# Landing semaphores for the last gather pair: two half-group waits on two ring slots, in place of per-tile waits

A Trainium2 kernel in raw Bass, reviewed for correctness before it was run.

## The reference

~~~python
import numpy as np
import jax
import jax.numpy as jnp
def _softmax(x, axis=-1):
    return jax.nn.softmax(x, axis=axis)
def _gelu(x):
    return jax.nn.gelu(x, approximate=True)
def _silu(x):
    return jax.nn.silu(x)
def _sigmoid(x):
    return jax.nn.sigmoid(x)
def _layernorm(x, axis=-1, eps=1e-05):
    m = jnp.mean(x, axis=axis, keepdims=True)
    v = jnp.var(x, axis=axis, keepdims=True)
    return (x - m) / jnp.sqrt(v + eps)
def _scatter_add(tgt, idx, src, axis=0):
    return tgt.at[idx].add(src)
def _segment_sum(src, seg, n):
    return jax.ops.segment_sum(src, seg, n)
kernel_name = 'mk_gnn_resnorm_d2_gnn_r8_9bbbae'
def setup_inputs(seed: int=0):
    np.random.seed(seed)
    _w = jnp.asarray
    def _rec_inputs():
        import jax
        import jax.numpy as jnp
        _gk = jax.random.key(seed)
        x = -0.0003713 + 1 * jax.random.normal(jax.random.fold_in(_gk, 1), (12500, 128), jnp.float32)
        _s = jax.random.randint(jax.random.fold_in(_gk, 2), (100000,), 0, 12500, jnp.int32)
        _d = jax.random.randint(jax.random.fold_in(_gk, 3), (100000,), 0, 12500, jnp.int32)
        _loop = jnp.arange(12500, dtype=jnp.int32)
        src = jnp.concatenate([_s, _d, _loop])
        dst = jnp.concatenate([_d, _s, _loop])
        _o = jnp.argsort(dst, stable=True)
        src = src[_o]
        dst = dst[_o]
        edge_type_8 = jax.random.randint(jax.random.fold_in(_gk, 13), (212500,), 0, 8, jnp.int32)
        return (x, src, dst, edge_type_8)
    x, src, dst, edge_type_8 = _rec_inputs()
    def _L0_gnn_setup():
        import jax, jax.numpy as jnp
        import numpy as np
        N_ENT = 12500
        def _rgcn_layer(x, W, SW, b, src, dst, rel):
            xt = jnp.einsum('nd,rde->rne', x, W)
            msg = xt[rel, src]
            agg = jax.ops.segment_sum(msg, dst, num_segments=x.shape[0])
            return jax.nn.relu(agg + x @ SW + b)
        key = jax.random.key(seed)
        ks = jax.random.split(key, 8)
        d, R, E = (128, 8, 75000)
        scale = 1.0 / np.sqrt(d)
        return {'entity_emb': jax.random.normal(ks[0], (N_ENT, d), dtype=jnp.float32), 'w1': jax.random.normal(ks[1], (R, d, d), dtype=jnp.float32) * scale, 'sl1': jax.random.normal(ks[2], (d, d), dtype=jnp.float32) * scale, 'b1': jnp.zeros((d,), dtype=jnp.float32), 'w2': jax.random.normal(ks[3], (R, d, d), dtype=jnp.float32) * scale, 'sl2': jax.random.normal(ks[4], (d, d), dtype=jnp.float32) * scale, 'b2': jnp.zeros((d,), dtype=jnp.float32), 'edge_index': jax.random.randint(ks[5], (2, E), 0, N_ENT, dtype=jnp.int64), 'edge_type': jax.random.randint(ks[6], (E,), 0, R, dtype=jnp.int64)}
    _L0_gnn_all = _L0_gnn_setup()
    _L0_gnn_in = {k: v for k, v in _L0_gnn_all.items() if k in ('w1', 'sl1', 'b1', 'w2', 'sl2', 'b2')}
    del _L0_gnn_all
    def _L1_gnn_setup():
        import jax, jax.numpy as jnp
        import numpy as np
        N_NODES = 12500
        N_EDGES = 400000
        D_IN = 128
        D_HID = 128
        D_OUT = 128
        key = jax.random.key(seed)
        ks = jax.random.split(key, 7)
        x = jax.random.normal(ks[0], (N_NODES, D_IN), dtype=jnp.float32)
        src = jax.random.randint(ks[1], (N_EDGES,), 0, N_NODES, dtype=jnp.int32)
        dst = jax.random.randint(ks[2], (N_EDGES,), 0, N_NODES, dtype=jnp.int32)
        W1 = jax.random.normal(ks[3], (D_IN, D_HID), dtype=jnp.float32) * D_IN ** (-0.5)
        b1 = jax.random.normal(ks[4], (D_HID,), dtype=jnp.float32) * 0.01
        W2 = jax.random.normal(ks[5], (D_HID, D_OUT), dtype=jnp.float32) * D_HID ** (-0.5)
        b2 = jax.random.normal(ks[6], (D_OUT,), dtype=jnp.float32) * 0.01
        return {'x': x, 'src': src, 'dst': dst, 'W1': W1, 'b1': b1, 'W2': W2, 'b2': b2}
    _L1_gnn_all = _L1_gnn_setup()
    _L1_gnn_in = {k: v for k, v in _L1_gnn_all.items() if k in ('W1', 'b1', 'W2', 'b2')}
    del _L1_gnn_all
    return {'x': x, 'src': src, 'dst': dst, 'edge_type_8': edge_type_8, 'L0_gnn_w1': _L0_gnn_in['w1'], 'L0_gnn_sl1': _L0_gnn_in['sl1'], 'L0_gnn_b1': _L0_gnn_in['b1'], 'L0_gnn_w2': _L0_gnn_in['w2'], 'L0_gnn_sl2': _L0_gnn_in['sl2'], 'L0_gnn_b2': _L0_gnn_in['b2'], 'L1_gnn_W1': _L1_gnn_in['W1'], 'L1_gnn_b1': _L1_gnn_in['b1'], 'L1_gnn_W2': _L1_gnn_in['W2'], 'L1_gnn_b2': _L1_gnn_in['b2']}
def reference(x, src, dst, edge_type_8, L0_gnn_w1, L0_gnn_sl1, L0_gnn_b1, L0_gnn_w2, L0_gnn_sl2, L0_gnn_b2, L1_gnn_W1, L1_gnn_b1, L1_gnn_W2, L1_gnn_b2):
    import jax
    import jax.numpy as jnp
    def _L0_gnn_ref(entity_emb, w1, sl1, b1, w2, sl2, b2, edge_index, edge_type):
        import jax, jax.numpy as jnp
        import numpy as np
        N_ENT = 12500
        def _rgcn_layer(x, W, SW, b, src, dst, rel):
            xt = jnp.einsum('nd,rde->rne', x, W)
            msg = xt[rel, src]
            agg = jax.ops.segment_sum(msg, dst, num_segments=x.shape[0])
            return jax.nn.relu(agg + x @ SW + b)
        src, dst = (edge_index[0], edge_index[1])
        x = _rgcn_layer(entity_emb, w1, sl1, b1, src, dst, edge_type)
        x = _rgcn_layer(x, w2, sl2, b2, src, dst, edge_type)
        return x
    def _L1_gnn_ref(x, src, dst, W1, b1, W2, b2):
        import jax, jax.numpy as jnp
        import numpy as np
        N_NODES = 12500
        N_EDGES = 400000
        D_IN = 128
        D_HID = 128
        D_OUT = 128
        N = x.shape[0]
        deg = jax.ops.segment_sum(jnp.ones_like(dst, dtype=jnp.float32), dst, num_segments=N)
        d_invsqrt = jnp.maximum(deg, 1.0) ** (-0.5)
        d_invsqrt = d_invsqrt[:, None]
        feat = jax.nn.relu(x @ W1 + b1)
        h = feat * d_invsqrt
        agg = jax.ops.segment_sum(h[src], dst, num_segments=N)
        feat = feat - agg * d_invsqrt
        return feat @ W2 + b2
    edge_index = jnp.stack([src, dst])
    x = _layernorm(x + _L0_gnn_ref(x, L0_gnn_w1, L0_gnn_sl1, L0_gnn_b1, L0_gnn_w2, L0_gnn_sl2, L0_gnn_b2, edge_index, edge_type_8), axis=-1)
    x = _layernorm(x + _L1_gnn_ref(x, src, dst, L1_gnn_W1, L1_gnn_b1, L1_gnn_W2, L1_gnn_b2), axis=-1)
    return x
_drawn_inputs = setup_inputs
def setup_inputs(seed=0):
    import zlib
    import numpy as np
    out = dict(_drawn_inputs(seed))
    spreads = {'L0_gnn_b1': (0.0, 0.1), 'L0_gnn_b2': (0.0, 0.8)}
    factors = {'L1_gnn_b1': 8.0, 'L1_gnn_b2': 5.92}
    for name, (base, spread) in spreads.items():
        noise = np.random.default_rng([zlib.crc32(name.encode()), seed]).standard_normal(out[name].shape)
        drawn = base * np.exp(spread * noise) if base else spread * noise
        out[name] = jnp.asarray(drawn.astype(out[name].dtype))
    for name, factor in factors.items():
        out[name] = (out[name] * factor).astype(out[name].dtype)
    return out
~~~

## The kernel before

This version failed with a semaphore race:

~~~text
SemaphoreRace: PE (I-12648) waits for semaphore $140 r1_landed4 >= 3264, which can be met by Pool (I-1073) (incremented it to 3264) and also by Pool (I-1091) (incremented it to 3360): on hardware the wait may pass after either.
~~~

Parts that the change does not touch are left out, as marked.

~~~python
import concourse.bass as bass
from concourse import mybir
from contextlib import ExitStack
F32 = mybir.dt.float32
I32 = mybir.dt.int32
BF16 = mybir.dt.bfloat16
ALU = mybir.AluOpType
ACT = mybir.ActivationFunctionType
AX = mybir.AxisListType
P = 128
D = 128
N = 12500
E = 212500
NREL = 8
EPS = 1e-5
KG = 7
GN = 64
TN = 16
TK = TN * NREL
RING = 8
PAIR = 2
PR = RING // PAIR
PT = PAIR * KG
BUFS = 2
UN = RING * KG
TB = 119
NTB = 14
NT = TB * NTB
NG = NT // KG
IT = NG // RING
TILES = -(-E // P)
class Part:
    def __init__(self, at, tiles):
        self.at, self.tiles, self.groups = at, tiles, len(tiles)
        self.pairs = range(at, at + len(tiles) // PAIR)
    def of(self, h):
        return self.tiles[h - self.at * PAIR]
FULL = Part(0, [KG] * RING)
LEFT = Part(0, [min(KG, TILES - g * KG) for g in range(IT * RING, NG)])
LEFT_PARTS = [Part(0, LEFT.tiles[:PAIR]), Part(1, LEFT.tiles[PAIR:])]
ENDS = len(LEFT.pairs)
NGP = NG // PAIR
OFFS = 16
assert NT % KG == 0 and min(LEFT.tiles) > 0 and NG % PAIR == 0 and RING % PAIR == 0 and PR % BUFS == 0
assert LEFT.groups % PAIR == 0 and BUFS < ENDS < PR and PAIR == BUFS and PT <= OFFS
CH = 512
CB = CH // P
NCH = -(-N // CH)
LASTN = N - (NCH - 1) * CH
LASTB = -(-LASTN // P)
NB = (NCH - 1) * CB + LASTB
NPAD = NB * P
assert LASTB == 2
ACC = NPAD + GN
NODE_BITS = 5
NODES = 1 << NODE_BITS
COLS = GN // NODES + 1
SPOTS = COLS * NODES
DEG_COLS = NPAD // NODES
assert CH % NODES == 0 and NPAD % NODES == 0
SPREAD0 = CH - NODES
SPREAD = SPREAD0 + CB * P
IOTA_BANK = 3
# ... lines 64 to 74 left out
def build(nc, x, src, dst, rel, w1, sl1, b1, w2, sl2, b2, gw1, gb1, gw2, gb2, out):
    with ExitStack() as top:
        def sb(name, shape, dt=F32):
            return top.enter_context(nc.sbuf_tensor(name, shape, dt))
        def scratch(name, *shape):
            return nc.dram_tensor(name, shape, F32, kind="Internal").ap()
# ... lines 81 to 111 left out
        c.passed = top.enter_context(nc.semaphore("passed"))
        c.psum = [top.enter_context(nc.psum_tensor(f"bank{i}", [P, CH], F32)) for i in range(8)]
# ... lines 114 to 132 left out
class Blocks:
    def __init__(self, nc, ctx):
        def sb(name, shape, dt=F32):
            return ctx.enter_context(nc.sbuf_tensor(f"b_{name}", shape, dt))
        self.spot = sb("spot", [P, NT])
        self.gs_low, self.gs_block, self.gb_i = sb("gs_low", [P, NG], I32), sb("gs_block", [P, NG]), sb("gb_i", [1, NG], I32)
class Prologue:
    def __init__(self, nc, ctx, c, edges, loads, tile_lo_d, tile_hi_d):
        def sb(name, shape, dt=F32):
            return ctx.enter_context(nc.sbuf_tensor(f"p_{name}", shape, dt))
        def sem(name):
            return ctx.enter_context(nc.semaphore(f"p_{name}"))
# ... lines 145 to 150 left out
        self.rawf = [by_block(part[3 + i]) for i in range(3)]
        assert 6 * w <= ACC and NG % 2 == 0
        self.tlo, self.thi, self.tspan = sb("tlo", [TB, NTB]), sb("thi", [TB, NTB]), sb("tspan", [TB, NTB])
        self.pairs = NG // 2
        self.glo7, self.ghi7 = sb("glo7", [self.pairs, 2, KG]), sb("ghi7", [self.pairs, 2, KG])
        self.glo2, self.ghi2 = sb("glo2", [self.pairs, 2]), sb("ghi2", [self.pairs, 2])
        self.widest = sb("widest", [TB, 2])
# ... lines 158 to 161 left out
        self.count, self.above = sb("count", [P, IT]), sb("above", [P, 1])
        (self.padded, self.consts, self.ident0, self.weights_in, self.dst_f, self.other_f, self.tiles, self.turned,
         self.placed, self.src_placed, self.tile_out, self.group_in, self.lo_in, self.steps, self.widest_ready,
         self.turned2, self.zeroed, self.ready, self.iota_in, self.iota_out) = (
            sem(n) for n in ("padded", "consts", "ident0", "weights_in", "dst_f", "other_f", "tiles", "turned",
                             "placed", "src_placed", "tile_out", "group_in", "lo_in", "steps", "widest_ready",
                             "turned2", "zeroed", "ready", "iota_in", "iota_out"))
        self.raw_in = [sem(f"raw_in{n}") for n in range(3)]
    CONSTS = 12
    BANKS = -(-NTB // 4)
    def sync(self, sync):
# ... lines 173 to 175 left out
        for a, r, done in zip(self.edges, self.raw, self.raw_in):
# ... lines 177 to 180 left out
            sync.dma_start(r[full - before:full - before + 1, NTB - 1, 0:E - full * P],
                           a[full * P:E].rearrange("(p e) -> p e", p=1)).then_inc(done, 16)
        sync.wait_ge(self.tiles, 2)
        for to, of in ((self.tile_lo_d, self.tlo), (self.tile_hi_d, self.thi)):
            sync.dma_start(to.rearrange("(j p) -> p j", p=TB), of[:, :], allow_slow_non_contiguous=True
                           ).then_inc(self.tile_out, 16)
        sync.wait_ge(self.tile_out, 32)
        sync.dma_start(self.c.lo_b[:, :], self.tile_lo_d.partition_broadcast(P)).then_inc(self.lo_in, 16)
        for to, of in ((self.glo7, self.tile_lo_d), (self.ghi7, self.tile_hi_d)):
            sync.dma_start(to[:, :, :], of.rearrange("(p g k) -> p g k", g=2, k=KG)).then_inc(self.group_in, 16)
        for to, of in self.loads:
            sync.dma_start(to[:], of).then_inc(self.weights_in, 16)
        sync.wait_ge(self.ready, 1)
    def pool(self, pool):
# ... lines 195 to 209 left out
    def pe(self, pe):
# ... lines 211 to 213 left out
        for a in range(3):
            if a == 0:
                pe.wait_ge(self.dst_f, 1)
            else:
                pe.wait_ge(self.other_f, a)
            for j0 in range(0, NTB, 4):
# ... lines 220 to 225 left out
                n += 1
        assert n == 3 * self.BANKS and 2 * self.BANKS == 8
        pe.wait_ge(self.src_placed, self.BANKS)
        pe.wait_ge(self.widest_ready, 1)
# ... lines 230 to 238 left out
    def act(self, act, first):
# ... lines 240 to 251 left out
        act.wait_ge(self.turned, 3 * self.BANKS)
        act.wait_ge(self.tiles, 2)
        zero(act, c, c.acc[:, :]).then_inc(self.zeroed, 1)
        act.wait_ge(self.ready, 1)
        act.wait_ge(self.src_placed, self.BANKS)
    def dve(self, dve):
# ... lines 258 to 265 left out
        dve.wait_ge(self.dst_f, 1)
        dve.tensor_reduce(self.tlo[:, :], self.rawf[0], AX.X, ALU.min).then_inc(self.tiles, 1)
        dve.tensor_reduce(self.thi[:, :], self.rawf[0], AX.X, ALU.max).then_inc(self.tiles, 1)
        for a, to in ((0, c.node), (2, c.relf)):
            for m in range(self.BANKS):
                dve.wait_ge(self.turned, a * self.BANKS + m + 1)
                self.place(dve.tensor_copy, to, a, m).then_inc(self.placed, 1)
        ch = Chain(dve, self.steps, 0)
        dve.wait_ge(self.tiles, 2)
        ch.then(dve.tensor_tensor(self.tspan[:, :], self.thi[:, :], self.tlo[:, :], ALU.subtract))
        ch.then(dve.tensor_reduce(self.widest[:, 0:1], self.tspan[:, :], AX.X, ALU.max))
# ... lines 277 to 309 left out
        ch.then(dve.tensor_scalar(sp[:, 2:3], sp[:, 5:6], 1.0, None, ALU.add))
        for at, part in enumerate(LEFT_PARTS):
            first = IT * RING + part.at * PAIR
            ch.then(dve.tensor_reduce(sp[:, 6 + at:7 + at], c.glo[0:1, first:first + part.groups], AX.X, ALU.min))
# ... lines 314 to 322 left out
def by_group(a):
    return a[:, :].rearrange("p (g k) -> p g k", k=KG)
def zero(act, c, ap):
    return act.copy(ap, c.zeros_bf[0:ap.shape[0], 0:1].broadcast_to([*ap.shape]))
def window_columns(dve, c, ch, gs, start, t2):
    gsb = bc_last(gs[:, :], KG)
    ch.then(dve.scalar_tensor_tensor(by_group(t2), gsb, float(GN - TN), by_group(start), ALU.add, ALU.min))
    ch.then(dve.tensor_scalar(c.gs8[:, :], gs[0:1, :], float(NREL), None, ALU.mult))
    by_pair = lambda ap: ap.rearrange("o (p j) -> o p j", j=PAIR)
    ch.then(dve.scalar_tensor_tensor(
        c.off_i[:, :, 0:PT].rearrange("o p (j k) -> o p j k", k=KG),
        t2[0:1, :].rearrange("o (p j k) -> o p j k", j=PAIR, k=KG), float(NREL),
        bc_last(by_pair(c.gs8[:, :]), KG), ALU.mult, ALU.subtract))
    ch.then(dve.tensor_scalar(c.gs_i[:, :], gs[0:1, :], float(NPAD), None, ALU.min))
    ch.then(dve.tensor_tensor(t2[:, :], c.node[:, :], t2[:, :], ALU.subtract))
def node_blocks(dve, c, ch, gs):
# ... lines 339 to 343 left out
    ch.then(dve.tensor_scalar(b.gb_i[:, :], b.gs_block[0:1, :], 1.0 / NODES, float(DEG_COLS), ALU.mult, ALU.min))
    ch.then(dve.tensor_tensor(by_group(b.spot), by_group(c.node), bc_last(b.gs_block[:, :], KG), ALU.subtract))
def windows(dve, c, ch):
    t1, t2 = c.t
    n = ch.n
    ch.then(dve.tensor_scalar(c.gs[:, :], c.glo[:, :], c.step_g[:, 0:1], None, ALU.add))
    if c.blocks:
        spot = c.blocks.spot
        node_blocks(dve, c, ch, c.gs)
        ch.then(dve.tensor_tensor(by_group(t1), by_group(c.node), bc_last(c.gs[:, :], KG), ALU.subtract))
        ch.then(dve.tensor_scalar(t2[:, :], t1[:, :], 0.0, None, ALU.is_ge))
        ch.then(dve.scalar_tensor_tensor(t2[:, :], t1[:, :], float(GN), t2[:, :], ALU.is_lt, ALU.mult))
        ch.then(dve.scalar_tensor_tensor(spot[:, :], spot[:, :], 1.0, t2[:, :], ALU.add, ALU.mult))
        ch.then(dve.tensor_scalar(c.carry[:, :], c.step_t[:, :], FAR, -1.0, ALU.mult, ALU.add))
        ch.then(dve.tensor_scalar(spot[:, :], spot[:, :], c.carry[:, 0:1], None, ALU.add))
    ch.then(dve.tensor_tensor(by_group(t1), by_group(c.lo_b), bc_last(c.gs[:, :], KG), ALU.max))
    ch.then(dve.tensor_scalar(t1[:, :], t1[:, :], c.step_t[:, 0:1], None, ALU.add))
    window_columns(dve, c, ch, c.gs, t1, t2)
    ch.then(dve.tensor_tensor(t1[:, :], c.node[:, :], t1[:, :], ALU.is_ge))
    ch.then(dve.scalar_tensor_tensor(t2[:, :], t2[:, :], float(NREL), c.relf[:, :], ALU.mult, ALU.add))
    ch.then(dve.scalar_tensor_tensor(t2[:, :], t2[:, :], 1.0, t1[:, :], ALU.add, ALU.mult))
    ch.then(dve.tensor_scalar(c.key[:, :], t2[:, :], -1.0, None, ALU.add))
    ch.then(dve.tensor_scalar(c.step_t[:, :], c.step_t[:, :], float(TN), None, ALU.add))
    ch.then(dve.tensor_scalar(c.carry[:, :], c.step_t[:, :], float(GN), float(GN), ALU.is_ge, ALU.mult))
    ch.then(dve.tensor_tensor(c.step_t[:, :], c.step_t[:, :], c.carry[:, :], ALU.subtract))
    ch.then(dve.tensor_tensor(c.step_g[:, :], c.step_g[:, :], c.carry[:, :], ALU.add))
    assert ch.n - n == window_steps(c)
def window_steps(c):
    return 28 if c.blocks else 16
FAR = 1048576.0
class Chunk:
    def __init__(self, q, k, m, s=0, b=CB):
        self.k, self.m, self.s, self.b, self.n = k, m, s, b, b * P
        self.last = s == 1
        self.i = q if self.last else q * (NCH - 1) + k
        self.free = m + 1 - s
        self.cols = bass.ds(k * CH, self.n)
        self.blocks = bass.ds(k * CB, b)
def last_two(q):
    m = q * NCH + (NCH - 2)
    return [Chunk(q, NCH - 2, m), Chunk(q, NCH - 1, m + 1, 1, LASTB)]
def by_chunk(eng, c, q, iteration, early, late):
    def reach(k):
        since = eng.value_load(c.ends_i[0:1, bass.ds(k, 1)], min_val=0, max_val=IT)
        until = eng.value_load(c.ends_i[0:1, bass.ds(k + 1, 1)], min_val=0, max_val=IT)
        with eng.If(since < until):
            with eng.Fori(since, until) as i:
                iteration(i, FULL)
        eng.end_ifs()
    early(eng, [Chunk(q, 0, q * NCH)])
    with eng.Fori(0, NCH - 2) as k:
        m = eng.snap(q * NCH + k)
        reach(k)
        late(eng, [Chunk(q, k, m)], [Chunk(q, k + 1, m + 1)])
    two = last_two(q)
    early(eng, two[1:])
    reach(NCH - 2)
    reach(NCH - 1)
    for part, chunk in zip(LEFT_PARTS, two):
        iteration(IT, part)
        late(eng, [chunk], [])
def rounds_of(eng, c, which, most):
    return eng.value_load(c.rounds_i[0:1, which:which + 1], min_val=1, max_val=most)
class Gathers:
    def __init__(self, nc, ctx, c, tag, table, which, most, incs):
        def sem(name):
            return ctx.enter_context(nc.semaphore(f"{tag}_{name}"))
        self.c, self.table, self.which, self.most, self.incs = c, table, which, most, incs
        self.rows = ctx.enter_context(nc.sbuf_tensor(f"{tag}_rows", [P, UN, D], F32))
        self.idx = ctx.enter_context(nc.sbuf_tensor(f"{tag}_idx", [P, UN], I32))
        self.landed = [sem(f"landed{h}") for h in range(RING)]
        assert [s.num - self.landed[0].num for s in self.landed] == list(range(RING))
        self.cleared = sem("cleared")
        self.idx_ready = sem("idx_ready")
        self.summed = sem("summed")
    def start(self, pe):
        pe.sem_inc(self.summed, self.incs * PR)
    def pairs_summed(self, q, i, p):
        return q * (self.incs * NGP) + (i * (self.incs * PR) + self.incs * (p + 1))
    def cols(self, p):
        return self.idx[:, p * PT:(p + 1) * PT]
    def first(self, act):
        for p in range(PR):
            act.copy(self.cols(p), self.c.src_i[:, p * PT:(p + 1) * PT]).then_inc(self.idx_ready, 1)
    def take(self, act, p, q, i):
        act.wait_ge(self.idx_ready, (q * (IT + 1) + i - 1) * PR + p + 1)
        act.wait_ge(self.summed, self.pairs_summed(q, i, p))
        act.copy(self.cols(p), self.c.src_i[:, bass.ds(i * UN + p * PT, PT)]).then_inc(self.idx_ready, 1)
    def again(self, act, q):
        for p in range(PR):
            self.take(act, p, q + 1, 0)
    def run(self, pool, ready):
        def iteration(q, i, part):
            for p in part.pairs:
                pool.wait_ge(self.idx_ready, (q * (IT + 1) + i) * PR + p + 1)
                gate(pool, self.c.passed)
                for h in range(p * PAIR, (p + 1) * PAIR):
                    for s in range(h * KG, h * KG + part.of(h)):
                        pool.indirect_dma_start(
                            out=self.rows[:, s, :], out_offset=None, in_=self.table[:, :],
                            in_offset=bass.IndirectOffsetOnAxis(ap=self.idx[:, s:s + 1], axis=0)
                        ).then_inc(self.landed[h], 16)
        def one_round(q):
            with pool.Fori(0, IT) as i:
                iteration(q, i, FULL)
            iteration(q, IT, LEFT)
        pool.sem_inc(self.cleared, 1)
        one_round(0)
        if ready is not None:
            pool.wait_ge(ready, 1)
            gate(pool, self.c.passed)
        rounds = rounds_of(pool, self.c, self.which, self.most)
        with pool.If(rounds > 1):
            with pool.Fori(1, rounds) as q:
                pool.wait_ge(self.summed, q * (self.incs * NGP) + self.incs * PR)
                gate(pool, self.c.passed)
                landed = range(self.landed[0].num, self.landed[0].num + RING)
                pool.dma_reset(landed)
                pool.sem_clear(landed)
                pool.sem_inc(self.cleared, 1)
                one_round(q)
        pool.end_ifs()
    def wait_rows(self, pe, h, i, tiles):
        pe.wait_ge(self.landed[h], (i * KG + tiles) * 16)
    def by_tile(self, part, h):
        return part is LEFT_PARTS[-1] and h >= (ENDS - 1) * PAIR
def relational_sum(nc, ctx, c, tag, table, W, tail, prologue):
    def sb(name, shape, dt=F32):
        return ctx.enter_context(nc.sbuf_tensor(f"{tag}_{name}", shape, dt))
    def sem(name):
        return ctx.enter_context(nc.semaphore(f"{tag}_{name}"))
    most = 4 * (N // GN + 1) + 1
    g = Gathers(nc, ctx, c, tag, table, 0, most, PAIR)
    summed = g.summed
    S = sb("S", [P, BUFS, PT, TK])
    agg = sb("agg", [P, RING, GN, NREL])
    c.t = [S[:, :, :, :].rearrange("p b k n -> p (b k n)")[:, 0:NT],
           agg[:, :, :, :].rearrange("p h n r -> p (h n r)")[:, 0:NT]]
    counts = prologue is not None
    hot = sb("hot", [P, BUFS, PT, SPOTS], BF16) if counts else None
    placed = sb("placed", [P, BUFS, PAIR, SPOTS], BF16) if counts else None
    hot_ready = sem("hot_ready")
    agg_out = sem("agg_out")
    mixed = sem("mixed")
    added = sem("added")
    counted = sem("counted")
    tallied = sem("tallied")
    tables = sem("tables")
    steps, table_steps, setup = sem("steps"), sem("table_steps"), sem("setup")
    zeroed, zeros = (prologue.zeroed, 2) if prologue else (sem("zeroed"), 1)
    agg_ps, mix_ps, cnt_ps = c.psum[0:2], c.psum[2], c.psum[5][0:NODES, 0:PAIR * COLS]
    NIT = IT + ENDS
    block = ctx.enter_context(nc.Block())
    @block.sync
    def _(sync):
        if prologue:
            prologue.sync(sync)
        tail.sync(sync, rounds_of(sync, c, 0, most))
    @block.scalar
    def _(act):
        if prologue:
            prologue.act(act, g.first)
        else:
            g.first(act)
            zero(act, c, c.acc[:, :]).then_inc(zeroed, 1)
        tail.start_act(act)
        rounds = rounds_of(act, c, 0, most)
        with act.Fori(0, rounds) as q:
            def iteration(i, part):
                n = act.snap(q * NG + i * RING)
                act.wait_ge(mixed, q * NIT + i + 1)
                gate(act, c.passed)
                for h in range(part.at * PAIR, part.at * PAIR + part.groups):
                    act.wait_ge(summed, n + (h + 1 + RING))
                    act.copy(agg[:, h, :, :], agg_ps[h % BUFS][:, :].rearrange("p (n r) -> p n r", r=NREL)
                             ).then_inc(agg_out, 1)
                    if part is FULL and h % PAIR == PAIR - 1:
                        g.take(act, h // PAIR, q, i + 1)
            by_chunk(act, c, q, iteration, tail.act_early, tail.act_late)
            g.again(act, q)
        tail.end_act(act, rounds)
    @block.gpsimd
    def _(pool):
        if prologue:
            prologue.pool(pool)
        g.run(pool, prologue and prologue.ready)
    @block.tensor
    def _(pe):
        g.start(pe)
        pe.sem_inc(mixed, 1)
        tail.start_pe(pe)
        if prologue:
            prologue.pe(pe)
        rounds = rounds_of(pe, c, 0, most)
        with pe.Fori(0, rounds) as q:
            pe.wait_ge(tables, q + 1)
            pe.wait_ge(g.cleared, q + 1)
            gate(pe, c.passed)
            def iteration(i, part):
                n = pe.snap(q * NG + i * RING)
                np = pe.snap(q * NGP + i * PR)
                def mix(at, h0, groups):
                    pe.wait_ge(agg_out, n + (h0 + groups + BUFS))
                    pe.wait_ge(added, q * NIT + i + (at + 1))
                    for r in range(NREL):
                        mm = pe.matmul(mix_ps[:, 0:groups * GN], W[:, r, :], agg[:, h0:h0 + groups, :, r],
                                       start=(r == 0), stop=(r == NREL - 1))
                    mm.then_inc(mixed, 1)
                for p in part.pairs:
                    pb = p % BUFS
                    _, offs = nc.values_load_multi_w_load_instructions(
                        c.off_i[0:1, bass.ds(i * PR + p, 1), :], engines=bass.OrderedEngineSet([pe.engine]),
                        min_val=0, max_val=(GN - TN) * NREL, skip_runtime_bounds_check_because="clamped on the chip")
                    for j in range(PAIR):
                        h = p * PAIR + j
                        pe.wait_ge(agg_out, n + (h + 1))
                        pe.matmul(agg_ps[j][:, :], c.zeros_bf[:, :], c.zeros, start=True, stop=False,
                                  skip_group_check=True)
                        if j == 0:
                            pe.wait_ge(hot_ready, np + (p + 1))
                            if counts:
                                pe.wait_ge(tallied, np + (p + 1))
                                for of in range(PAIR):
                                    for b in range(COLS):
                                        at = of * COLS + b
                                        mm = pe.matmul(cnt_ps[:, at:at + 1],
                                                       placed[:, pb, of, b * NODES:(b + 1) * NODES], c.one_bf[:, :],
                                                       start=True, stop=True)
                                mm.then_inc(counted, 1)
                        tiles = part.of(h)
                        if not g.by_tile(part, h):
                            g.wait_rows(pe, h, i, tiles)
                        for k in range(tiles):
                            if g.by_tile(part, h):
                                g.wait_rows(pe, h, i, k + 1)
                            mm = pe.matmul(agg_ps[j][:, bass.ds(offs[j * KG + k], TK)], g.rows[:, h * KG + k, :],
                                           S[:, pb, j * KG + k, :], start=False, stop=(k == tiles - 1),
                                           skip_group_check=True)
                        mm.then_inc(summed, 1)
                    if part is not FULL:
                        mix(p, p * PAIR, PAIR)
                if part is FULL:
                    mix(0, 0, RING)
            by_chunk(pe, c, q, iteration, tail.pe_early, tail.pe_late)
    @block.vector
    def _(dve):
        dve.sem_inc(added, 1)
        dve.sem_inc(agg_out, BUFS)
        dve.sem_inc(tallied, 1)
        if prologue:
            prologue.dve(dve)
        tail.start_dve(dve)
        rounds = rounds_of(dve, c, 0, most)
        with dve.If(rounds > 1):
            dve.memset(c.step_t[:, :], 0.0).then_inc(setup, 1)
            dve.memset(c.step_g[:, :], 0.0).then_inc(setup, 1)
            dve.wait_ge(setup, 2)
            gate(dve, c.passed)
        dve.end_ifs()
        def one_hot(p, q, i, ch):
            b = p % BUFS
            at = bass.ds(i * UN + p * PT, PT)
            dve.wait_ge(summed, g.pairs_summed(q, i, p - BUFS + PR))
            if counts:
                ch.then(dve.tensor_tensor(hot[:, b, :, :], spots.unsqueeze(1).broadcast_to([P, PT, SPOTS]),
                                          bc_last(c.blocks.spot[:, at], SPOTS), ALU.is_equal))
                with nc.allow_low_precision("counts of at most KG"):
                    dve.tensor_reduce(placed[:, b, :, :], hot[:, b, :, :].rearrange("p (j k) n -> p j n k", k=KG), AX.X,
                                      ALU.add)
            dve.tensor_tensor(S[:, b, :, :], c.iota[:, :].unsqueeze(1).broadcast_to([P, PT, TK]),
                              bc_last(c.key[:, at], TK), ALU.is_equal).then_inc(hot_ready, 1)
        spots = c.iota[:, 0:SPOTS]
        first_steps = BUFS if counts else 0
        def ahead(part, p):
            return part is FULL or p + BUFS < ENDS
        def part_steps(part):
            adds = part.groups - 1 if part is FULL else len(part.pairs) * (PAIR - 1)
            return (len(part.pairs) + sum(ahead(part, p) for p in part.pairs) if counts else 0) + adds
        left_steps = [part_steps(part) for part in LEFT_PARTS]
        round_steps = first_steps + IT * part_steps(FULL) + sum(left_steps)
        with dve.Fori(0, rounds) as q:
            with dve.If(rounds > 1):
                windows(dve, c, Chain(dve, table_steps, q * window_steps(c)))
                gate(dve, c.passed)
            dve.end_ifs()
            dve.sem_inc(tables, 1)
            ch = Chain(dve, steps, q * round_steps)
            for p in range(BUFS):
# ... lines 632 to 634 left out
            def iteration(i, part):
                np = dve.snap(q * NGP + i * PR)
                before = left_steps[0] if part is LEFT_PARTS[1] else 0
                ch = Chain(dve, steps, q * round_steps + (i * part_steps(FULL) + (first_steps + before)))
                def load(table, most):
                    _, values = nc.values_load_multi_w_load_instructions(
# ... lines 641 to 644 left out
                def add(at, starts):
# ... lines 646 to 652 left out
                    dve.wait_ge(added, q * NIT + i + (at + 2))
                blocks_at = load(c.blocks.gb_i, DEG_COLS) if counts else None
                starts = load(c.gs_i, NPAD) if part is not FULL else None
                for p in part.pairs:
                    first = (p - part.at) * PAIR
# ... lines 658 to 665 left out
                    if ahead(part, p):
                        one_hot((p + BUFS) % PR, q, i + (p + BUFS) // PR, ch)
                    if part is not FULL:
                        add(p, starts[first:first + PAIR])
                if part is FULL:
                    add(0, load(c.gs_i, NPAD))
                gate(dve, c.passed)
                assert ch.n == part_steps(part)
            by_chunk(dve, c, q, iteration, tail.dve_early, tail.dve_late)
        tail.end_dve(dve)
def plain_sum(nc, ctx, c, table, tail):
    tag = "r3"
    def sb(name, shape, dt=F32):
        return ctx.enter_context(nc.sbuf_tensor(f"{tag}_{name}", shape, dt))
    def sem(name):
        return ctx.enter_context(nc.semaphore(f"{tag}_{name}"))
    most = N // GN + 2
    g = Gathers(nc, ctx, c, tag, table, 1, most, 1)
    summed = g.summed
    S = sb("S", [P, BUFS, PT, GN])
    hot_ready = sem("hot_ready")
    added = sem("added")
    steps, table_steps, setup, zeroed = sem("steps"), sem("table_steps"), sem("setup"), sem("zeroed")
    sum_ps = c.psum[0:2]
    block = ctx.enter_context(nc.Block())
    @block.sync
    def _(sync):
        tail.sync(sync, rounds_of(sync, c, 1, most))
    @block.scalar
    def _(act):
        g.first(act)
        zero(act, c, c.acc[:, :]).then_inc(zeroed, 1)
        rounds = rounds_of(act, c, 1, most)
        with act.Fori(0, rounds) as q:
            def iteration(i, part):
                if part is FULL:
                    for p in range(PR):
                        g.take(act, p, q, i + 1)
            by_chunk(act, c, q, iteration, tail.act_early, tail.act_late)
            g.again(act, q)
        tail.end_act(act, rounds)
    @block.gpsimd
    def _(pool):
        g.run(pool, None)
    @block.tensor
    def _(pe):
        g.start(pe)
        rounds = rounds_of(pe, c, 1, most)
        with pe.Fori(0, rounds) as q:
            pe.wait_ge(g.cleared, q + 1)
            gate(pe, c.passed)
            def iteration(i, part):
                np = pe.snap(q * NGP + i * PR)
                for p in part.pairs:
                    b = p % BUFS
                    pe.wait_ge(added, np + (p + 1))
                    pe.wait_ge(hot_ready, np + (p + 1))
                    for j in range(PAIR):
                        h = p * PAIR + j
                        tiles = part.of(h)
                        if not g.by_tile(part, h):
                            g.wait_rows(pe, h, i, tiles)
                        for k in range(tiles):
                            if g.by_tile(part, h):
                                g.wait_rows(pe, h, i, k + 1)
                            mm = pe.matmul(sum_ps[b][:, j * GN:(j + 1) * GN], g.rows[:, h * KG + k, :],
                                           S[:, b, j * KG + k, :], start=(k == 0), stop=(k == tiles - 1))
                    mm.then_inc(summed, 1)
            by_chunk(pe, c, q, iteration, tail.pe_early, tail.pe_late)
    @block.vector
    def _(dve):
        dve.sem_inc(added, BUFS)
        tail.start_dve(dve)
        dve.memset(c.step_g[:, :], 0.0).then_inc(setup, 1)
        dve.wait_ge(setup, 1)
        rounds = rounds_of(dve, c, 1, most)
        def one_hot(p, q, i):
            dve.wait_ge(summed, g.pairs_summed(q, i, p - BUFS + PR))
            dve.tensor_tensor(
                S[:, p % BUFS, :, :], c.iota[:, 0:GN].unsqueeze(1).broadcast_to([P, PT, GN]),
                bc_last(c.key[:, bass.ds(i * UN + p * PT, PT)], GN), ALU.is_equal).then_inc(hot_ready, 1)
        per_table = 4
        with dve.Fori(0, rounds) as q:
            ch = Chain(dve, table_steps, q * per_table)
            ch.then(dve.tensor_scalar(c.gs[:, :], c.glo[:, :], c.step_g[:, 0:1], None, ALU.add))
            ch.then(dve.tensor_scalar(c.gs_i[:, :], c.gs[0:1, :], float(NPAD), None, ALU.min))
            ch.then(dve.tensor_tensor(by_group(c.key), by_group(c.node), bc_last(c.gs[:, :], KG), ALU.subtract))
            ch.then(dve.tensor_scalar(c.step_g[:, :], c.step_g[:, :], float(GN), None, ALU.add))
            assert ch.n == per_table
            for p in range(BUFS):
                one_hot(p, q, 0)
            dve.wait_ge(zeroed, 1)
            gate(dve, c.passed)
            def iteration(i, part):
                np = dve.snap(q * NGP + i * PR)
                ch = Chain(dve, steps, np * (PAIR - 1) + part.at * (PAIR - 1))
                _, starts = nc.values_load_multi_w_load_instructions(
                    c.gs_i[0:1, bass.ds(i * RING + part.at * PAIR, part.groups)], engines=bass.OrderedEngineSet([dve.engine]),
                    min_val=0, max_val=NPAD, skip_runtime_bounds_check_because="clamped on the chip")
                for p in part.pairs:
                    dve.wait_ge(summed, np + (p + 1 + PR))
                    for j in range(PAIR):
                        window = c.acc[:, bass.ds(starts[(p - part.at) * PAIR + j], GN)]
                        ins = dve.tensor_tensor(window, window, sum_ps[p % BUFS][:, j * GN:(j + 1) * GN], ALU.add)
                        if j < PAIR - 1:
                            ch.then(ins)
                    ins.then_inc(added, 1)
                    dve.wait_ge(added, np + (p + 1 + BUFS))
                    if part is FULL or p + BUFS < ENDS:
                        one_hot((p + BUFS) % PR, q, i + (p + BUFS) // PR)
                gate(dve, c.passed)
            by_chunk(dve, c, q, iteration, tail.dve_early, tail.dve_late)
        tail.end_dve(dve)
def rows(table, ch):
    return table[ch.cols, :].rearrange("(p a) f -> p a f", a=ch.b)
def rows_of_all(table, tile, ch):
    if not ch.last:
        return rows(table, ch), tile[:, :, :]
    assert LASTN % LASTB == 0
    return table[N - LASTN:N, :].rearrange("(p a) f -> p a f", a=LASTB), tile[0:LASTN // LASTB, :, :]
def load_rows(eng, to, table, ch, landed):
    if table.shape[0] == N:
        of, to = rows_of_all(table, to, ch)
        eng.dma_start(to, of).then_inc(landed, 16)
    else:
        eng.dma_start(to[:, :, :], rows(table, ch)).then_inc(landed, 16)
def rows_in(ch, tables=1):
    return (ch.i + 1) * (16 * tables)
# ... lines 794 to 816 left out
def every(ch, a):
    return slice(a, a + ch.b * (P - 1) + 1, ch.b)
def turn_rows(pe, ch, to, of, ident):
    for a in range(ch.b):
        mm = pe.transpose(to[:, every(ch, a)], of[:, a, :], ident[:, :])
    return mm
def turn_nodes(pe, ch, to, of, ident):
    for a in range(ch.b):
        mm = pe.transpose(to[:, a * P:(a + 1) * P], of[:, every(ch, a)], ident[:, :])
    return mm
def turn_within(pe, ch, to, of, ident):
    for a in range(ch.b):
        mm = pe.transpose(to[:, a * P:(a + 1) * P], of[:, a, :], ident[:, :])
    return mm
class Sets:
# ... lines 832 to 839 left out
    def sb(self, name, shape):
        return self.ctx.enter_context(self.nc.sbuf_tensor(f"{self.tag}_{name}", shape, F32))
    def sem(self, name):
        return self.ctx.enter_context(self.nc.semaphore(f"{self.tag}_{name}"))
# ... lines 844 to 1070 left out
class Tail3:
# ... lines 1072 to 1087 left out
    def sync(self, sync, rounds):
# ... lines 1089 to 1094 left out
        def store(ch):
            sync.wait_ge(self.o_done, ch.m + 1)
            o = self.o[ch.s]
            to, of = rows_of_all(self.result, o, ch)
            sync.dma_start(to, of).then_inc(self.out, 16)
        def settle(ch, chunks=1):
            sync.wait_ge(self.out, ch.m * 16 + 16)
# ... lines 1102 to 1181 left out
_INS = ['x', 'src', 'dst', 'edge_type_8', 'L0_gnn_w1', 'L0_gnn_sl1', 'L0_gnn_b1', 'L0_gnn_w2', 'L0_gnn_sl2',
        'L0_gnn_b2', 'L1_gnn_W1', 'L1_gnn_b1', 'L1_gnn_W2', 'L1_gnn_b2']
def kernel(**inputs):
# ... lines 1185 to 1190 left out
    for name in _INS:
        a = _np.ascontiguousarray(inputs[name])
        arrays[f"in_{name}_dram"] = a
        args.append(nc.dram_tensor(f"in_{name}_dram", a.shape, _mybir.dt.from_np(a.dtype), kind="ExternalInput").ap())
    o = nc.dram_tensor("out_0_dram", (N, D), _mybir.dt.float32, kind="ExternalOutput").ap()
# ... lines 1196 to 1199 left out
~~~

## The change

In the leftover iteration the last pair of groups should start its matmuls before all of its gathered rows have landed. Per-tile waits on one semaphore were ambiguous, so each of these groups is cut into two halves. The first half counts on the group's own `landed[h]`. The second counts on `landed[h + PAIR]`, a ring slot that the leftover iteration does not otherwise use, so each wait covers the whole of its half.

~~~diff
--- before.py
+++ after.py
@@ -403,8 +403,11 @@
         iteration(IT, part)
         late(eng, [chunk], [])
 def rounds_of(eng, c, which, most):
     return eng.value_load(c.rounds_i[0:1, which:which + 1], min_val=1, max_val=most)
+def halves(part, h):
+    tiles = part.of(h)
+    return (tiles + 1) // 2 if part is not FULL and h >= (ENDS - 1) * PAIR else tiles
 class Gathers:
     def __init__(self, nc, ctx, c, tag, table, which, most, incs):
         def sem(name):
             return ctx.enter_context(nc.semaphore(f"{tag}_{name}"))
@@ -437,13 +440,14 @@
             for p in part.pairs:
                 pool.wait_ge(self.idx_ready, (q * (IT + 1) + i) * PR + p + 1)
                 gate(pool, self.c.passed)
                 for h in range(p * PAIR, (p + 1) * PAIR):
-                    for s in range(h * KG, h * KG + part.of(h)):
+                    for k in range(part.of(h)):
+                        s, slot = h * KG + k, h if k < halves(part, h) else h + PAIR
                         pool.indirect_dma_start(
                             out=self.rows[:, s, :], out_offset=None, in_=self.table[:, :],
                             in_offset=bass.IndirectOffsetOnAxis(ap=self.idx[:, s:s + 1], axis=0)
-                        ).then_inc(self.landed[h], 16)
+                        ).then_inc(self.landed[slot], 16)
         def one_round(q):
             with pool.Fori(0, IT) as i:
                 iteration(q, i, FULL)
             iteration(q, IT, LEFT)
@@ -462,12 +466,14 @@
                 pool.sem_clear(landed)
                 pool.sem_inc(self.cleared, 1)
                 one_round(q)
         pool.end_ifs()
-    def wait_rows(self, pe, h, i, tiles):
-        pe.wait_ge(self.landed[h], (i * KG + tiles) * 16)
-    def by_tile(self, part, h):
-        return part is LEFT_PARTS[-1] and h >= (ENDS - 1) * PAIR
+    def wait_rows(self, pe, part, h, i, k):
+        tiles, half = part.of(h), halves(part, h)
+        if k == 0:
+            pe.wait_ge(self.landed[h], (i * KG + half) * 16)
+        elif k == half:
+            pe.wait_ge(self.landed[h + PAIR], (i * KG + tiles - half) * 16)
 def relational_sum(nc, ctx, c, tag, table, W, tail, prologue):
     def sb(name, shape, dt=F32):
         return ctx.enter_context(nc.sbuf_tensor(f"{tag}_{name}", shape, dt))
     def sem(name):
@@ -570,13 +576,10 @@
                                                        placed[:, pb, of, b * NODES:(b + 1) * NODES], c.one_bf[:, :],
                                                        start=True, stop=True)
                                 mm.then_inc(counted, 1)
                         tiles = part.of(h)
-                        if not g.by_tile(part, h):
-                            g.wait_rows(pe, h, i, tiles)
                         for k in range(tiles):
-                            if g.by_tile(part, h):
-                                g.wait_rows(pe, h, i, k + 1)
+                            g.wait_rows(pe, part, h, i, k)
                             mm = pe.matmul(agg_ps[j][:, bass.ds(offs[j * KG + k], TK)], g.rows[:, h * KG + k, :],
                                            S[:, pb, j * KG + k, :], start=False, stop=(k == tiles - 1),
                                            skip_group_check=True)
                         mm.then_inc(summed, 1)
@@ -722,13 +725,10 @@
                     pe.wait_ge(hot_ready, np + (p + 1))
                     for j in range(PAIR):
                         h = p * PAIR + j
                         tiles = part.of(h)
-                        if not g.by_tile(part, h):
-                            g.wait_rows(pe, h, i, tiles)
                         for k in range(tiles):
-                            if g.by_tile(part, h):
-                                g.wait_rows(pe, h, i, k + 1)
+                            g.wait_rows(pe, part, h, i, k)
                             mm = pe.matmul(sum_ps[b][:, j * GN:(j + 1) * GN], g.rows[:, h * KG + k, :],
                                            S[:, b, j * KG + k, :], start=(k == 0), stop=(k == tiles - 1))
                     mm.then_inc(summed, 1)
             by_chunk(pe, c, q, iteration, tail.pe_early, tail.pe_late)
~~~

## The check

The check is the build for the chip, then a run in the instruction-level simulator with its race detector on. The run must end, and the outputs must be finite and agree with the reference within bounds. The ways it can end:

A. it passes
B. a data race: two accesses to the same memory (SBUF, PSUM or DRAM) that nothing orders, a PSUM bank conflict among them
C. a semaphore race: a wait that different increments can meet, or an increment or clear that is not ordered with a wait and can change what the wait sees
D. deadlock or hang: instructions wait on each other for ever, whether the build finds the cycle, the simulator stops, or the run times out
E. NaN or inf turns up in an output or on the way
F. wrong values: finite, but they differ from the reference by more than the check allows
G. a read of memory that was never written or still holds another tile's data, or an access out of bounds
H. the build refuses the kernel: no space, an operand or instruction that the hardware rules do not allow, or a check of the builder such as low-precision accumulation
I. the chip stops the program with an error

## The review, before the run

Constants: TILES = 1661, NG = 238, IT = 29, `LEFT.tiles` = [7,7,7,7,7,2], ENDS = 3. `halves` therefore splits only h = 4 (4 + 3 tiles) and h = 5 (1 + 1). The second halves go to slots 6 and 7.

**Shapes and indices (safe).** Pool uses `LEFT` and PE uses `LEFT_PARTS[1]`. Both give `of(4)` = 7 and `of(5)` = 2, so both sides split alike. For FULL and for h < 4, `half == tiles`, so the second branch never runs and the first is the old whole-group wait. Row slot `s = h * KG + k` is unchanged, and so is the index column. `h + PAIR` is at most 7, inside RING.

**Totals in the leftover iteration (safe).** After 29 full trips every `landed` semaphore stands at 29·7·16 = 3248.
- Slot 4 reaches 3312 and the wait is (203+4)·16 = 3312.
- Slot 5 reaches 3264 and the wait is 3264.
- Slot 6 reaches 3296 and the wait is (203+7−4)·16 = 3296.
- Slot 7 reaches 3264 and the wait is 3264.

Each of these waits asks for the complete total, so the reported ambiguity on `landed4` is gone and no wait starves.

**Reuse across rounds (safe).** Pool waits for `summed` of the whole previous round before `dma_reset` and `sem_clear`. PE waits for `cleared` before the next round. The last matmul of every split group follows its second wait, so the clear comes after all of them.

**Slots 6 and 7 across the boundary from trip 28 to the leftover (least trust).** In trip 28 PE waits for `landed[6] >= (28·7+7)·16 = 3248` when it reaches h = 6, in pair 3. The new leftover increments of slot 6 are issued in pair **2**. Their only guard is `pool.wait_ge(self.idx_ready, (q * (IT + 1) + i) * PR + p + 1)` with i = 29, p = 2.

That count comes from `g.take(act, 2, q, 29)`, which waits for `pairs_summed(q, 29, 2)`. With the initial credit of `incs * PR`, that value means pairs 0 to 2 of trip 28 are summed. It says nothing about pair 3.

PE raises `summed` at the end of h = 5 and only then reaches the wait on `landed[6]`. The leftover gathers into slot 6 are thus not ordered after that wait. The same holds for slot 7 and h = 7.

With numbers: before the wait for 3248 is known to have passed, ten gathers may be in flight on slot 6. Seven are from trip 28 and three are from leftover h = 4. Six of the first and one of the second also make 3248, and one tile of trip 28 may then still be missing.

Pool's issue order does not help. The Trainium skill, "DMA: Bandwidth & Descriptors", states that DMAs on one queue need not finish in order, and that two in flight on one semaphore can fill each other's count. The earlier report shows that the detector treats gathers from Pool as unordered.

Before this change every slot was safe here, because a slot's next gathers waited for the `summed` of the pair that used that slot. Borrowing `h + PAIR` breaks that pairing. `plain_sum` has the same gap with `incs` = 1. The `gate` body is not shown, but the same call serves every engine with no count of PE's progress.

In simulated time the overlap is unlikely: about 28 gathers lie between, and PE reaches its wait soon after pair 2. A detector that looks only at increments made before the wait passes would miss it. One that follows ordering would report it at the late increment.

**Memory (safe).** Rows of slots 28 to 41 are overwritten only after pair 2 of trip 28 is summed. Rows of h = 6 and 7 are not written in the leftover iteration. All rows that are read are gathered first.

**Numerics and PSUM (safe).** Matmul order and the start and stop flags are unchanged. A wait in the middle of an accumulation was there before.

**Build and deadlock (safe).** No new memory or semaphores are added. No shown caller of `by_tile` remains, and Pool waits for nothing new.

Chances: A 0.27, B 0.03, C 0.65, D 0.01, E 0.005, F 0.015, G 0.01, H 0.005, I 0.005.

Forecast: C

## The result

The version failed with a semaphore race.

~~~text
SemaphoreRace: Pool (I-1085) increments semaphore 142:r1_landed6 from 3248 to 3264 and is not ordered after PE (I-12521)'s wait for it >= 3248, which can be met by Pool (I-939) (incremented it to 3152), Pool (I-942) (incremented it to 3168), Pool (I-945) (incremented it to 3184), Pool (I-948) (incremented it to 3200), Pool (I-951) (incremented it to 3216), Pool (I-954) (incremented it to 3232), Pool (I-957) (incremented it to 3248) and also by Pool (I-942) (incremented it to 3168), Pool (I-945) (incremented it to 3184), Pool (I-948) (incremented it to 3200), Pool (I-951) (incremented it to 3216), Pool (I-954) (incremented it to 3232), Pool (I-957) (incremented it to 3248) and this update: on hardware the wait may pass after either.
~~~

## The repair

A later version passed the same check. Against the failing version:

~~~diff
--- before.py
+++ after.py
@@ -408,20 +408,20 @@
     tiles = part.of(h)
     return (tiles + 1) // 2 if part is not FULL and h >= (ENDS - 1) * PAIR else tiles
 class Gathers:
     def __init__(self, nc, ctx, c, tag, table, which, most, incs):
         def sem(name):
             return ctx.enter_context(nc.semaphore(f"{tag}_{name}"))
         self.c, self.table, self.which, self.most, self.incs = c, table, which, most, incs
         self.rows = ctx.enter_context(nc.sbuf_tensor(f"{tag}_rows", [P, UN, D], F32))
         self.idx = ctx.enter_context(nc.sbuf_tensor(f"{tag}_idx", [P, UN], I32))
-        self.landed = [sem(f"landed{h}") for h in range(RING)]
-        assert [s.num - self.landed[0].num for s in self.landed] == list(range(RING))
+        self.landed = [sem(f"landed{h}") for h in range(RING + PAIR)]
+        assert [s.num - self.landed[0].num for s in self.landed] == list(range(RING + PAIR))
         self.cleared = sem("cleared")
         self.idx_ready = sem("idx_ready")
         self.summed = sem("summed")
     def start(self, pe):
         pe.sem_inc(self.summed, self.incs * PR)
     def pairs_summed(self, q, i, p):
         return q * (self.incs * NGP) + (i * (self.incs * PR) + self.incs * (p + 1))
     def cols(self, p):
         return self.idx[:, p * PT:(p + 1) * PT]
@@ -436,49 +436,49 @@
         for p in range(PR):
             self.take(act, p, q + 1, 0)
     def run(self, pool, ready):
         def iteration(q, i, part):
             for p in part.pairs:
                 pool.wait_ge(self.idx_ready, (q * (IT + 1) + i) * PR + p + 1)
                 gate(pool, self.c.passed)
                 for h in range(p * PAIR, (p + 1) * PAIR):
                     for k in range(part.of(h)):
-                        s, slot = h * KG + k, h if k < halves(part, h) else h + PAIR
+                        s, slot = h * KG + k, h if k < halves(part, h) else RING + h % PAIR
                         pool.indirect_dma_start(
                             out=self.rows[:, s, :], out_offset=None, in_=self.table[:, :],
                             in_offset=bass.IndirectOffsetOnAxis(ap=self.idx[:, s:s + 1], axis=0)
                         ).then_inc(self.landed[slot], 16)
         def one_round(q):
             with pool.Fori(0, IT) as i:
                 iteration(q, i, FULL)
             iteration(q, IT, LEFT)
         pool.sem_inc(self.cleared, 1)
         one_round(0)
         if ready is not None:
             pool.wait_ge(ready, 1)
             gate(pool, self.c.passed)
         rounds = rounds_of(pool, self.c, self.which, self.most)
         with pool.If(rounds > 1):
             with pool.Fori(1, rounds) as q:
                 pool.wait_ge(self.summed, q * (self.incs * NGP) + self.incs * PR)
                 gate(pool, self.c.passed)
-                landed = range(self.landed[0].num, self.landed[0].num + RING)
+                landed = range(self.landed[0].num, self.landed[0].num + len(self.landed))
                 pool.dma_reset(landed)
                 pool.sem_clear(landed)
                 pool.sem_inc(self.cleared, 1)
                 one_round(q)
         pool.end_ifs()
     def wait_rows(self, pe, part, h, i, k):
         tiles, half = part.of(h), halves(part, h)
         if k == 0:
             pe.wait_ge(self.landed[h], (i * KG + half) * 16)
         elif k == half:
-            pe.wait_ge(self.landed[h + PAIR], (i * KG + tiles - half) * 16)
+            pe.wait_ge(self.landed[RING + h % PAIR], (tiles - half) * 16)
 def relational_sum(nc, ctx, c, tag, table, W, tail, prologue):
     def sb(name, shape, dt=F32):
         return ctx.enter_context(nc.sbuf_tensor(f"{tag}_{name}", shape, dt))
     def sem(name):
         return ctx.enter_context(nc.semaphore(f"{tag}_{name}"))
     most = 4 * (N // GN + 1) + 1
     g = Gathers(nc, ctx, c, tag, table, 0, most, PAIR)
     summed = g.summed
     S = sb("S", [P, BUFS, PT, TK])
~~~

## Which parts matter

Each of these was run through the same check:

- the repair without its part at lines 464 to 464 (from `landed = range(self.landed[0].num, self.landed[0].num + RING)`) of the failing version: passed the check
- only the part of the repair at lines 445 to 445 (from `s, slot = h * KG + k, h if k < halves(part, h) else h + PAIR`) of the failing version: was refused by the build ("IndexError: list index out of range /   line 535, in _: g.run(pool, prologue and prologue.ready) /   line 455, in run: one_round(0)")
- only the part of the repair at lines 475 to 475 (from `pe.wait_ge(self.landed[h + PAIR], (i * KG + tiles - half) * 16)`) of the failing version: was refused by the build ("IndexError: list index out of range /   line 590, in _: by_chunk(pe, c, q, iteration, tail.pe_early, tail.pe_late) /   line 403, in by_chunk: iteration(IT, part)")
- the repair without its part at lines 417 to 418 (from `self.landed = [sem(f"landed{h}") for h in range(RING)]`) of the failing version: was refused by the build ("IndexError: list index out of range /   line 535, in _: g.run(pool, prologue and prologue.ready) /   line 455, in run: one_round(0)")
- the repair without its part at lines 475 to 475 (from `pe.wait_ge(self.landed[h + PAIR], (i * KG + tiles - half) * 16)`) of the failing version: deadlocked ("DeadlockException: Deadlock detected! / simulate(): machine quiescent with 6 timeline(s) still parked — deadlock: /   core 0 I-12637: parked on SemWait { wait: SyncWait { sync_type: semaphore, id: 142, ant_name: Some("r1_landed6"), wait_mode: sem_ge_imm, wait_value: Some(3296), wait_reg: None }, receive_overhead_ns: 12 }")
- only the part of the repair at lines 417 to 418 (from `self.landed = [sem(f"landed{h}") for h in range(RING)]`) of the failing version: failed with a semaphore race, as before

## Why

**The fault.** Two lines borrow a ring slot for the second half of the last leftover pair. Pool counts with `h if k < halves(part, h) else h + PAIR`, and PE waits with `pe.wait_ge(self.landed[h + PAIR], (i * KG + tiles - half) * 16)`. For h = 4 that slot is 6, which the full trips use for group 6 in pair 3. The leftover issues these gathers in pair 2.

**The counts.** A full trip adds 7·16 = 112 to slot 6. After 28 trips it stands at 3136. The seven gathers of the last full trip, i = 28, raise it through 3152 to 3248, and PE waits there for 3248. The leftover's first gather on slot 6 is the step from 3248 to 3264 that the message names.

**The missing order.** For leftover pair 2, Pool waits for `idx_ready` ≥ 29·4 + 3 = 119 (q = 0). ACT supplies that count in `take(act, 2, 0, 29)`, after `summed` ≥ 29·8 + 6 = 238. Less the starting credit of 8, that is 230 = 28·8 + 6, so groups 0 to 5 of trip 28 are done. PE reaches its wait on slot 6 only after it has raised `summed` for group 5. Nothing therefore puts Pool's new increment after that wait.

Six gathers of trip 28 and one of the leftover also make 3248. These are exactly the two sets in the message: one with I-939 and without I-1085, the other the reverse.

**The repair.** It adds two semaphores to each `Gathers` and sends the second halves to `RING + h % PAIR`, that is slots 8 and 9. Only the leftover uses them. The wait becomes `(tiles - half) * 16`, which is 48 for h = 4 and 16 for h = 5, the full total from zero. Slots 6 and 7 again carry only their own group. This cures the ambiguity: no other gathers can fill either count.

**Which lines matter.**
- Lines 417–418, 445 and 475 work together. Without 417–418, or with 445 or 475 alone, the build stops with an `IndexError`. With 417–418 alone the race stays, because nothing uses the new semaphores.
- Without 475, PE in the second leftover part waits at h = 4, k = 4 for slot 6 ≥ 3296. Pool's three gathers for that half, in the same leftover pair, now increment slot 8. Slot 6 stays at 3248 and the machine stops.
- Line 464 (the clear over `len(self.landed)`) is not needed for this check: the repair without it passed. By the code it is needed when `rounds > 1`. Uncleared, slot 8 would already hold 48 in the second round and the wait would pass at once (not run).

**Not settled.** The run does not show how many rounds it made. By the code, slot 7 and the gathers of `plain_sum` have the same gap, but the printed message reports neither.

## On a chip

It could do harm on a chip. The Trainium skill, "DMA: Bandwidth & Descriptors", says that when two DMAs in flight share a semaphore, later completions can fill an earlier DMA's count while its data is still missing; here a matmul of the last full trip could then read a row that had not landed and give a wrong sum. How likely the overlap is on a chip was not run: in the simulated run the count already stood at 3248 when the late increment came.

## The review in hindsight

The review found the fault and chose the right letter. The deciding step was to follow the guard on the borrowed slot back to its source: "It says nothing about pair 3." It then gave the alternative sum, "Six of the first and one of the second also make 3248", which the message repeats gather by gather.

Before that it checked the totals and found them complete, and did not stop there. The totals show that no wait starves; they do not show that an earlier wait on the same semaphore has passed.

One count is loose. "about 28 gathers lie between" does not say between what: 28 is right for leftover groups 0 to 3, between pair 3 of trip 28 and leftover pair 2. Between the last gather of group 6 and the first new one on slot 6 come 7 for group 7, those 28, and 4 for the first half of group 4, so 39. This bears only on how likely the overlap is, not on the missing order.

The 0.27 left on A rested on a detector that might look only at increments made before the wait passes. The message shows that it also judges a later increment that is not ordered after the wait.

## What to carry to other kernels

When a semaphore is lent to a second use, find the last wait of its first use and the guard on the first increment of the second, and show that the guard comes after that wait or, for a `wait_ge`, after every increment that it counts. Correct final totals do not prove it, because a mix of old and new completions can reach the earlier threshold. A semaphore used by one group of DMAs only, with a wait for its full total, avoids that mix within one round; where the code runs again, check also that the semaphore is cleared in order between rounds. Move the increments and the wait together: moving only the increments deadlocked here.
